# A change to a kernel

A Trainium2 kernel in raw Bass. Each change is traced through the code before it is run; then its result is given, and at the end why.

## The inputs

From the reference program:

~~~python
kernel_name = 'mk_adaln_ffn_d2_seqx_r4_9c569e'
~~~

The reference program's inputs, by name, type and shape:

~~~text
x: float32 [8, 256, 256]
itok_B_0_8: int32 [8]
itok_B_0_6: int32 [8]
L0_cond_W1: float32 [10, 256, 64]
L0_cond_b1: float32 [10, 64]
L0_cond_W2: float32 [10, 64, 256]
L0_cond_b2: float32 [10, 256]
L0_cond_gamma: float32 [10, 256]
L0_cond_beta: float32 [10, 256]
L0_ffn_w1: float32 [1024, 256]
L0_ffn_conv_w: float32 [1024, 1, 3]
L0_ffn_conv_b: float32 [1024]
L0_ffn_w2: float32 [256, 1024]
L1_cond_down_w: float32 [8, 256, 128]
L1_cond_down_b: float32 [8, 128]
L1_cond_up_w: float32 [8, 128, 256]
L1_cond_up_b: float32 [8, 256]
L1_cond_ln_g: float32 [8, 256]
L1_cond_ln_b: float32 [8, 256]
L1_ffn_router_weight: float32 [16, 256]
L1_ffn_router_bias: float32 [16]
L1_ffn_w_gate: float32 [16, 128, 256]
L1_ffn_w_up: float32 [16, 128, 256]
L1_ffn_w_down: float32 [16, 256, 128]
~~~

## The kernel

This version passes the check below. Parts that the changes do not touch are left out, as marked.

~~~python
from contextlib import ExitStack
import concourse.bass as bass
from concourse import mybir
ALU = mybir.AluOpType
ACT = mybir.ActivationFunctionType
AX_X = mybir.AxisListType.X
F32 = mybir.dt.float32
BF16 = mybir.dt.bfloat16
I32 = mybir.dt.int32
U32 = mybir.dt.uint32
P = 128
MAGIC = 1.5 * 2.0 ** 23
# ... lines 13 to 15 left out
GROUPS, GROUPS_KEPT, TOP_K = 4, 2, 4
NEG_INF = -1e9
ROUTED_SCALE = 2.5
def build(nc, x, xT, id0, id1, l0_w1, l0_b1, l0_w2b2, l0_gamma, l0_beta, w1T, conv, w2T,
          l1_down, l1_down_b, l1_up, l1_up_b, l1_gamma, l1_beta, routerT, router_bias,
          gate_upT, downT, out, sent, done):
    NB, S, D = x.shape
    TOK = NB * S
    NT = TOK // P
    TB = S // P
    DK = D // P
    A0 = l0_w1.shape[2]
    A1 = l1_down.shape[2]
    F = w1T.shape[1]
    FC = F // P
    NP = FC // 2
    E = routerT.shape[1]
# ... lines 33 to 49 stand in the diff
            return ctx.enter_context(nc.semaphore(name))
        p_pair = [ps(f"p_pair{n}", 512) for n in range(2)]
        p_tok = ps("p_tok", 2048)
        p_a = ps("p_a", 512)
        p_c = ps("p_c", 512)
        ident = sb("ident", [P, P])
        ones = sb("ones", [P, P])
        ones_b = sb("ones_b", [P, P], BF16)
        before = sb("before", [P, P], BF16)
        ternary1 = sb("ternary1", [P, DK, F], BF16)
# ... lines 60 to 69 left out
        xs = sb("xs", [P, NT, D])
        xTb = [sb(f"xTb{n}", [P, DK, S]) for n in range(2)]
# ... lines 72 to 79 stand in the diff
        mv_a = sb("mv_a", [P, TB, 2])
        rstd_a = sb("rstd_a", [P, TB])
# ... lines 82 to 100 stand in the diff
        yk = sb("yk", [P, TB, D])
        bn_c = sb("bn_c", [P, TB, 6])
        mv_c = sb("mv_c", [P, TB, 2])
        rstd_c = sb("rstd_c", [P, TB])
        xf = sb("xf", [P, TB, D])
        xfT = sb("xfT", [P, DK, S])
# ... lines 107 to 127 left out
        mask_b = sb("mask_b", [P, NT, E], BF16)
# ... lines 129 to 132 left out
        dest = sb("dest", [P, NT, TOP_K], I32)
        token = sb("token", [P, NT])
        lower = sb("lower", [P, GT, TOP_K, TOP_K])
# ... lines 136 to 170 stand in the diff
        s_p0 = [sem(f"s_p0_{n}") for n in range(2)]
        s_p1 = [sem(f"s_p1_{n}") for n in range(2)]
        s_dve = sem("s_dve")
        s_wsum = sem("s_wsum"); s_wtot = sem("s_wtot"); s_wscale = sem("s_wscale"); s_wround = sem("s_wround"); s_wclip = sem("s_wclip"); s_tern = sem("s_tern")
# ... lines 175 to 178 left out
        s_sT = sem("s_sT"); s_q2 = sem("s_q2"); s_zb = sem("s_zb"); s_zbT = sem("s_zbT")
        s_q2T = sem("s_q2T"); s_y2 = sem("s_y2"); s_x1 = sem("s_x1")
        s_x1b = sem("s_x1b"); s_x1T = sem("s_x1T"); s_x1Te = sem("s_x1Te"); s_zk = sem("s_zk")
        s_zr = sem("s_zr"); s_yk = sem("s_yk"); s_mvc = sem("s_mvc"); s_rsc = sem("s_rsc")
        s_xf = sem("s_xf"); s_xfT = sem("s_xfT"); s_xfTe = sem("s_xfTe"); s_rows = sem("s_rows")
        s_lgp = sem("s_lgp"); s_lg = sem("s_lg"); s_pool = sem("s_pool")
        s_score = sem("s_score"); s_route = sem("s_route"); s_mask = sem("s_mask"); s_pre = sem("s_pre"); s_dest = sem("s_dest")
# ... lines 186 to 195 stand in the diff
        N_P0 = 6 * 16
# ... lines 197 to 200 left out
        def registers(eng, table, first, count, most):
            return nc.values_load_multi_w_load_instructions(
                table[0:1, bass.ds(first, count)], engines=(eng.engine,), min_val=0, max_val=most,
                skip_runtime_bounds_check_because="the chip keeps what is loaded within these bounds")[1]
# ... lines 205 to 210 stand in the diff
        def run_group(stage, b, *part):
            for h, (_, hi) in enumerate(ROUTE):
                if b == hi - 1:
                    stage(h, *part)
# ... lines 215 to 217 left out
        def pe_pairs(m):
# ... lines 219 to 230 stand in the diff
        @block.sync
        def _(sp):
# ... lines 233 to 272 left out
            for i in range(4, NB + 3):
                if i < NB:
                    load_layer0(i)
                    n = E // (NB - 4)
                    part = slice((i - 4) * n, (i - 3) * n)
                    sp.dma_start(gate_up[:, part], gate_upT[part].rearrange("e (k p) n -> p e k n", p=P)).then_inc(s_ew, 16)
# ... lines 279 to 312 stand in the diff
            chain = [0]
            def link(ins):
                chain[0] += 1
                ins.then_inc(s_pool, 1)
                pool.wait_ge(s_pool, chain[0])
# ... lines 318 to 325 left out
            pool.affine_select(out=ident[:], in_=ident[:], compare_op=ALU.not_equal, fill=1.0, base=0,
                               pattern=[[-1, P]], channel_multiplier=1).then_inc(s_ident, 1)
            link(pool.memset(before[:], 0.0))
            pool.affine_select(out=before[:], in_=before[:], compare_op=ALU.is_ge, fill=1.0, base=0,
                               pattern=[[-1, P]], channel_multiplier=1).then_inc(s_ident, 1)
# ... lines 331 to 336 left out
            for n, p in enumerate(PE_PAIRS):
                for c in range(2):
                    for k in range(3):
                        pool.tensor_scalar(diag[:, n, c, k, :], ident[:], convs[:, 2 * p + c, k:k + 1], None,
                                           ALU.mult).then_inc(s_diag, 1)
            pool.iota(iota_e[:], pattern=[[1, E]], base=0, channel_multiplier=0,
                      allow_small_or_imprecise_dtypes=True).then_inc(s_iota, 1)
            pool.iota(iota_region[:], pattern=[[REGION, E]], base=0, channel_multiplier=0,
# ... lines 345 to 352 stand in the diff
            def rstd(b, mv, out_, ready, signal):
                pool.wait_ge(ready, b + 1)
                link(pool.tensor_scalar(out_[:], mv[:, :, 1], LN_EPS, None, ALU.add))
                pool.tensor_tensor(out_[:], out_[:], half[:, 0:TB], op=ALU.pow).then_inc(signal, 1)
            def residual_and_bias(b):
                pool.wait_ge(s_x1, TB * (b + 1))
                pool.wait_ge(s_p1[b % 2], N_P1 * seq(b))
                if b:
                    pool.wait_ge(s_yk, b)
                for j in range(TB):
                    ins = pool.tensor_tensor(x1b[:, j, :], xs[:, TB * b + j, :], bup[b % 2][:], op=ALU.add)
                ins.then_inc(s_x1b, 1)
            def send(h, k):
                lo, hi = tiles_of(h)
# ... lines 367 to 369 left out
                pool.wait_ge(s_dest, h + 1)
                pool.wait_ge(s_rows, t + 1)
                for c in range(TOP_K):
                    pool.indirect_dma_start(
# ... lines 374 to 395 stand in the diff
        def _(pe):
# ... lines 397 to 401 left out
            p_tok_use = {"sequence": None, "places": 0}
# ... lines 403 to 500 left out
            def normed_by_width(b):
                pe.wait_ge(s_xf, b + 1)
                for k in range(DK):
                    for j in range(TB):
                        ins = pe.transpose(p_c[:, k * S + j * P:k * S + (j + 1) * P], xf[:, j, k * P:(k + 1) * P], ident[:])
                ins.then_inc(s_xfT, 1)
            def logits(b):
                pe.wait_ge(s_xfTe, b + 1)
                if b == 0:
                    pe.wait_ge(s_small, 32)
                for j in range(TB):
                    for k in range(DK):
                        ins = pe.matmul(p_c[:, j * E:(j + 1) * E], xfT[:, k, j * P:(j + 1) * P], router[:, k, :],
                                        start=k == 0, stop=k == DK - 1)
                ins.then_inc(s_lgp, 1)
            def places(h):
# ... lines 517 to 544 stand in the diff
                run(logits, i - 5)
# ... lines 546 to 553 left out
                run(adapter1_hidden, i - 4)
# ... lines 555 to 573 stand in the diff
                pe.wait_ge(e_xTc, n + 1)
                if n >= 2:
                    pe.wait_ge(e_h, n - 1)
                for k in range(DK):
                    ins = pe.matmul(p_tok[:, n % 2 * 512:n % 2 * 512 + 2 * HI], xTe[n % 2][:, k, :],
                                    gate_up[:, bass.ds(e, 1), k, :], start=k == 0, stop=k == DK - 1)
                ins.then_inc(e_gu, 1)
            def hidden_by_width(n):
# ... lines 582 to 609 stand in the diff
                    if k in (1, 3):
# ... lines 611 to 615 left out
        def _(act):
            def copy(o, i_):
                return act.activation(o, i_, ACT.Copy)
# ... lines 619 to 695 left out
            def normed_by_width(b):
                act.wait_ge(s_xfT, b + 1)
                copy(xfT[:].rearrange("p k t -> p (k t)"), p_c[:, :]).then_inc(s_xfTe, 1)
            def normed_rows(b, j):
                act.wait_ge(s_xf, b + 1)
                t = TB * b + j
                if t >= RT:
                    act.wait_ge(s_sent[t % RT], t // RT * TOP_K * 16)
                copy(rows[:, t % RT, :, 0:D], xf[:, j:j + 1, :].to_broadcast([P, TOP_K, D])).then_inc(s_rows, 1)
            def scores(h):
                lo, hi = tiles_of(h)
                act.wait_ge(s_lg, ROUTE[h][1])
# ... lines 708 to 714 stand in the diff
                    weight_round(0, w1f)
# ... lines 716 to 735 left out
                    weight_integers(1, w2f, ternary2)
# ... lines 737 to 758 stand in the diff
                if b in PE_SUMS:
# ... lines 760 to 769 left out
        def _(dve):
            chain = [0]
            def mark(ins):
                chain[0] += 1
                ins.then_inc(s_dve, 1)
                return chain[0]
            def link(ins):
                dve.wait_ge(s_dve, mark(ins))
# ... lines 778 to 796 left out
            def norm(x_, y, o, mv, rs, ga, be):
# ... lines 798 to 801 left out
                for j in range(TB):
                    ins = dve.scalar_tensor_tensor(o[:, j, :], y[:, j, :], rs[:, j:j + 1], be[:], ALU.mult, ALU.add)
# ... lines 804 to 836 left out
            def conv_sides(b, p):
# ... lines 838 to 845 left out
                for c in range(2):
                    ch = 2 * p + c
                    dve.wait_ge(s_dve, marks[c])
                    ins = dve.scalar_tensor_tensor(cb[m % 2][:, c, :], gb[m % 2][:, c, 2:S + 2], convs[:, ch, 2:3],
# ... lines 850 to 863 left out
            def adapter1_stats(b):
                dve.wait_ge(s_yk, b + 1)
                if b:
                    dve.wait_ge(s_rsc, b)
                stats(p_c, bn_c, mv_c, s_mvc)
            def adapter1_norm(b):
                dve.wait_ge(s_rsc, b + 1)
                if b:
                    dve.wait_ge(s_xfT, b)
                    dve.wait_ge(s_rows, TB * b)
                norm(p_c, yk, xf, mv_c, rstd_c, ga1[b % 2], be1[b % 2]).then_inc(s_xf, 1)
            def keep_logits(b):
                dve.wait_ge(s_lgp, b + 1)
                dve.tensor_copy(lg[:, TB * b:TB * b + TB, :].rearrange("p t e -> p (t e)"),
                                p_c[:, 0:TB * E]).then_inc(s_lg, 1)
            routed = (score, choice, g_sum, g_gt, g_ge, g_first, g_rank, g_mask, g_pen, masked, top8, idx8,
                      onehot, picked, wk, wsum)
            def choose(h):
                lo, hi = tiles_of(h)
                n_t = hi - lo
                (score_, choice_, g_sum_, g_gt_, g_ge_, g_first_, g_rank_, g_mask_, g_pen_, masked_, top8_, idx8_,
                 onehot_, picked_, wk_, wsum_) = (a[:, 0:n_t] for a in routed)
# ... lines 886 to 892 stand in the diff
                dve.tensor_tensor(g_hi[:, 0:n_g], four[:, :, :, 0], four[:, :, :, 1], ALU.max)
                link(dve.tensor_tensor(g_two[:, 0:n_g], four[:, :, :, 0], four[:, :, :, 1], ALU.add))
# ... lines 895 to 907 left out
                def wide(a):
                    return a.rearrange("p t (g a) -> p (t g) a", a=1).to_broadcast([P, n_g, per])
                flat = masked_.rearrange("p t (g a) -> p (t g) a", g=GROUPS)
# ... lines 911 to 933 left out
                dve.scalar_tensor_tensor(wk_, wk_, ROUTED_SCALE, wsum_.rearrange("p (t a) -> p t a", a=1).to_broadcast(
                    [P, n_t, TOP_K]), ALU.mult, ALU.mult).then_inc(s_route, 1)
            def destinations(h):
# ... lines 937 to 942 stand in the diff
                        dve.wait_ge(s_sent[t % RT], t // RT * TOP_K * 16)
                for t in range(lo, hi):
                    if t == lo or t % RT == 0:
                        to = min(hi, (t // RT + 1) * RT)
                        r = slice(t % RT, t % RT + to - t)
# ... lines 948 to 991 stand in the diff
                    weight_sums()
                run(adapter0_stats, i)
                if i == 0:
                    weight_means()
# ... lines 996 to 1002 stand in the diff
                    weight_clip(1, w2f)
# ... lines 1004 to 1006 left out
                run(keep_logits, i - 4)
                run(hidden_scales, i - 2, 0)
# ... lines 1009 to 1041 stand in the diff
                dve.wait_ge(s_planes[0][b], 32)
                mine = xs[:, TB * b:TB * b + TB, :].rearrange("p j d -> p (j d)")
# ... lines 1044 to 1052 left out
def kernel(**inputs):
# ... lines 1054 to 1058 left out
    F, D = i["L0_ffn_w1"].shape
    conv = _np.concatenate([i["L0_ffn_conv_w"][:, 0, :], i["L0_ffn_conv_b"][:, None]], axis=1)
    E = i["L1_ffn_w_gate"].shape[0]
    NB, S, _ = i["x"].shape
# ... lines 1063 to 1089 left out
    args = [nc.dram_tensor(k, v.shape, _mybir.dt.from_np(v.dtype), kind="ExternalInput").ap() for k, v in arrays.items()]
    args.append(nc.dram_tensor("out_0", i["x"].shape, f32, kind="ExternalOutput").ap())
    args.append(nc.dram_tensor("sent", (E * (NB * S + 128) + 128, D + 2), f32, kind="Internal").ap())
    args.append(nc.dram_tensor("done", (4 * NB * S, D), f32, kind="Internal").ap())
# ... lines 1094 to 1096 left out
~~~

## The check

Each version is built for the chip and then run in the instruction-level simulator with its race detector on. The run must end, and the outputs must be finite and agree with the reference within bounds. A version can fail by a data race, a semaphore race, a deadlock, NaN or inf, wrong values, a read of memory that it has not written, or a refusal by the build. The simulator fills memory that was never written with NaN and refuses most reads of bytes that still belong to an earlier tile.

## Change 1, to the kernel above

~~~diff
--- before.py
+++ after.py
@@ -33,17 +33,25 @@
     HI = downT.shape[0]
     ROW = sent.shape[1]
     REGION = TOK + P
-    ROUTE = [(0, 2), (2, 4), (4, 6), (6, 7), (7, 8)]
+    ROUTE = [(0, 3), (3, 5), (5, 7), (7, 8)]
     GT = max(TB * (hi - lo) for lo, hi in ROUTE)
     PE_PAIRS = (3,)
     RT = 8
     assert A1 == P and HI == P and TB == 2 and DK == 2 and ROUTE[-1][1] == NB
-    LIVE = (TOP_K * TOK + E * (P - 1)) // P
-    RING = 8
-    TILES = (LIVE + RING - 1) // RING * RING
+    EARLY_GROUPS = 2
+    EARLY = (TOP_K * S * ROUTE[EARLY_GROUPS - 1][1] - E * (P - 1)) // P
+    TILES = (TOP_K * TOK + E * (P - 1)) // P
+    LATE = TILES - EARLY
+    BATCH = 8
+    XR, YR, BACK = 14, 24, 8
+    assert EARLY % BATCH == 0 and EARLY <= YR
     with ExitStack() as ctx:
         def sb(name, shape, dt=F32):
             return ctx.enter_context(nc.sbuf_tensor(name, shape, dt))
+        halves = {}
+        def pair(name, cols):
+            halves[name] = sb(name, [P, 2 * cols])
+            return [halves[name][:, n * cols:(n + 1) * cols] for n in range(2)]
         def ps(name, cols):
             return ctx.enter_context(nc.psum_tensor(name, [P, cols], F32))
         def sem(name):
@@ -72,8 +80,8 @@
         w1b = [sb(f"w1b{n}", [P, DK, A0]) for n in range(2)]
         w2b = [sb(f"w2b{n}", [A0 + 1, D]) for n in range(2)]
         b1b = [sb(f"b1b{n}", [A0, 1]) for n in range(2)]
-        ga0 = [sb(f"ga0_{n}", [P, D]) for n in range(2)]
-        be0 = [sb(f"be0_{n}", [P, D]) for n in range(2)]
+        ga0 = pair("ga0", D)
+        be0 = pair("be0", D)
         hT = sb("hT", [A0 + 1, S])
         ya = sb("ya", [P, TB, D])
         bn_a = sb("bn_a", [P, TB, 6])
@@ -82,19 +90,19 @@
         q1 = sb("q1", [P, 4, TB])
         za = sb("za", [P, TB, D])
         qT = [sb(f"qT{n}", [P, DK, S], BF16) for n in range(2)]
-        deq_bc = [sb(f"deq_bc{n}", [P, S]) for n in range(2)]
+        deq_bc = pair("deq_bc", S)
         gb = [sb(f"gb{n}", [P, 2, S + 2]) for n in range(2)]
         cb = [sb(f"cb{n}", [P, 2, S]) for n in range(2)]
         sbuf_s = [sb(f"act{n}", [P, FC, S]) for n in range(2)]
         q2 = sb("q2", [P, 4, TB])
         zb = sb("zb", [P, TB, F])
         q2T = sb("q2T", [P, FC, S], BF16)
-        wdn = [sb(f"wdn{n}", [P, DK, A1]) for n in range(2)]
-        wup = [sb(f"wup{n}", [P, D]) for n in range(2)]
+        wdn = [a.rearrange("p (k n) -> p k n", k=DK) for a in pair("wdn", DK * A1)]
+        wup = pair("wup", D)
         bdn = [sb(f"bdn{n}", [P, 1]) for n in range(2)]
-        bup = [sb(f"bup{n}", [P, D]) for n in range(2)]
-        ga1 = [sb(f"ga1_{n}", [P, D]) for n in range(2)]
-        be1 = [sb(f"be1_{n}", [P, D]) for n in range(2)]
+        bup = pair("bup", D)
+        ga1 = pair("ga1", D)
+        be1 = pair("be1", D)
         x1b = sb("x1b", [P, TB, D])
         x1T = sb("x1T", [P, DK, S])
         zk = sb("zk", [P, S])
@@ -136,35 +144,40 @@
         rank = sb("rank", [P, GT, TOP_K])
         home_f = sb("home_f", [P, GT, TOP_K])
         rows = sb("rows", [P, RT, TOP_K, ROW])
+        def flat(a):
+            return a.rearrange("p a b -> p (a b)")
         pad = sb("pad", [P, ROW])
-        cnt = sb("cnt", [1, 4, E])
+        cnt = sb("cnt", [1, 2, E])
         cnt_i = sb("cnt_i", [1, E], I32)
+        t_cnt = sb("t_cnt", [1, 5, E])
+        taken = sb("taken", [1, E + 1])
+        ends = sb("ends", [1, E])
         zrow = sb("zrow", [1, E])
-        tj = sb("tj", [1, TILES])
-        t_mask, t_prod = (sbuf_s[n][0:1, :, :].rearrange("a c t -> a (c t)")[:, 0:TILES * E].rearrange(
-            "a (t e) -> a t e", e=E) for n in range(2))
-        t_f = sb("t_f", [1, 3, TILES])
+        tj = sb("tj", [1, LATE])
+        t_mask, t_prod = (flat(a[:]).bitcast(F32)[0:1, 0:LATE * E].rearrange("a (t e) -> a t e", e=E) for a in (ternary1, q2T))
+        t_f = sb("t_f", [1, 3, LATE])
         t_e = sb("t_e", [1, TILES], I32)
         t_row = sb("t_row", [1, TILES], I32)
-        t_left = sb("t_left", [1, TOP_K, RING])
-        t_done = sb("t_done", [1, TOP_K * RING], I32)
+        t_left = sb("t_left", [1, TOP_K, BACK])
+        t_done = sb("t_done", [1, TOP_K * BACK], I32)
         spare = sb("spare", [P, TB * D])
-        xr = [sbuf_s[n // 4][:, 2 * (n % 4):2 * (n % 4) + 2, :].rearrange("p a b -> p (a b)")[:, 0:ROW] for n in range(RING)]
-        yr = [zb[:, n // 4, (n % 4) * D:(n % 4 + 1) * D] for n in range(RING)]
+        LAST = TB * D
+        zk_, spare_ = zk[:], spare[:]
+        xr = [flat(sbuf_s[n // 7][:])[:, n % 7 * ROW:(n % 7 + 1) * ROW] for n in range(XR)]
+        y_homes = [flat(zb[:]), *(flat(a[:]) for a in (*cb, *xTb, *gb, x1b)), spare_]
+        yr = [a[:, n * D:(n + 1) * D] for a in y_homes for n in range(a.shape[1] // D)]
         xTe = [x1T[:, :, n * P:(n + 1) * P] for n in range(2)]
-        sg = [yk[:, n, 0:HI] for n in range(2)]
+        sg = [zk_[:, n * HI:(n + 1) * HI] for n in range(2)]
         he = [ya[:, n, 0:HI] for n in range(2)]
         hTe = [za[:, n, 0:HI] for n in range(2)]
-        home = sb("home", [P, RING], I32)
-        def flat(a):
-            return a.rearrange("p a b -> p (a b)")
-        LAST = TB * D
+        home = sb("home", [P, YR], I32)
+        assert len(yr) == YR
         rows_f = rows[:].rearrange("p t k d -> p (t k d)")
         planes = [[rows_f[:, (k * NB + b) * LAST:(k * NB + b + 1) * LAST] for b in range(NB)] for k in range(2)]
         planes.append([flat(a[:]).bitcast(F32)[:, h * LAST:(h + 1) * LAST] for a in (ternary1, ternary2, q2T) for h in range(2)]
-                      + [flat(a[:]) for a in cb])
-        planes.append([flat(a[:])[:, 0:LAST] for a in (*xTb, *gb, x1b, xf, xfT)] + [spare[:]])
-        PE_SUMS = (NB - 2, NB - 1)
+                      + [halves[n][:] for n in ("ga0", "be0")])
+        planes.append([halves[n][:] for n in ("bup", "wup", "ga1", "be1", "wdn", "deq_bc")] + [flat(a[:]) for a in (xf, xfT)])
+        PE_SUMS = (NB - 3, NB - 2, NB - 1)
         s_const = sem("s_const"); s_ident = sem("s_ident"); s_iota = sem("s_iota")
         s_w1 = sem("s_w1"); s_w2 = sem("s_w2"); s_small = sem("s_small"); s_conv_w = sem("s_conv_w"); s_ew = sem("s_ew")
         s_x = [sem(f"s_in{n}") for n in range(2)]
@@ -186,10 +199,11 @@
         s_cnt = sem("s_cnt"); s_table = sem("s_table"); s_padr = sem("s_padr")
         s_sent = [sem(f"s_sent{n}") for n in range(RT)]
         s_pad = sem("s_pad")
-        s_xr = [sem(f"s_xr{n}") for n in range(RING)]
-        s_back = [sem(f"s_back{n}") for n in range(RING)]
+        s_xr = [sem(f"s_xr{n}") for n in range(XR)]
+        s_back = [sem(f"s_back{n}") for n in range(BACK)]
         e_xT = sem("e_xT"); e_xTc = sem("e_xTc"); e_gu = sem("e_gu"); e_sg = sem("e_sg")
-        e_h = sem("e_h"); e_hT = sem("e_hT"); e_hTc = sem("e_hTc"); e_y = sem("e_y"); e_yc = sem("e_yc")
+        e_h = sem("e_h"); e_hT = sem("e_hT"); e_hTc = sem("e_hTc"); e_y = sem("e_y")
+        e_ya = sem("e_ya"); e_yc = sem("e_yc")
         e_home = sem("e_home")
         s_planes = [[sem(f"s_planes{h}_{b}") for b in range(NB)] for h in range(2)]
         s_sum = sem("s_sum"); s_psum = sem("s_psum"); s_psumc = sem("s_psumc"); s_out = sem("s_out")
@@ -205,6 +219,19 @@
         def held(eng, table, first, count, most):
             return nc.values_load_multi_w_load_instructions(
                 table[0:1, bass.ds(first, count)], engines=(eng.engine,), min_val=0, max_val=most)[1]
+        def wait_loaded(eng, n):
+            eng.wait_ge(s_xr[n % XR], 16 * (n // XR + 1))
+        def wait_out(eng, n):
+            if n < EARLY:
+                eng.wait_ge(e_ya, n + 1)
+            else:
+                eng.wait_ge(e_yc, n - EARLY + 1)
+        def wait_back(eng, n):
+            eng.wait_ge(s_back[n % BACK], 16 * (n // BACK + 1))
+        def hT_place(n):
+            if n < EARLY:
+                return p_pair[n % 2][:, 2 * P:3 * P]
+            return (p_a, p_c)[n % 2][:, 0:P]
         def run(stage, b, *part):
             if 0 <= b < NB:
                 stage(b, *part)
@@ -219,12 +246,13 @@
             return m + 1 - side_pairs(m)
         def tiles_of(h):
             return TB * ROUTE[h][0], TB * ROUTE[h][1]
-        def send_padding(eng, first):
+        def send_padding(eng):
             eng.wait_ge(s_padr, 1)
+            eng.dma_start(sent[E * REGION:E * REGION + P, :], pad[:]).then_inc(s_pad, 16)
             eng.wait_ge(s_cnt, 1)
-            for e, c in enumerate(registers(eng, cnt_i, 0, E, TOK)):
-                if e % 2 == first:
-                    eng.dma_start(sent[bass.ds(c + e * REGION, P), :], pad[:]).then_inc(s_pad, 16)
+            for first in range(0, E, BATCH):
+                for e, c in enumerate(registers(eng, cnt_i, first, BATCH, TOK)):
+                    eng.dma_start(sent[bass.ds(c + (first + e) * REGION, P), :], pad[:]).then_inc(s_pad, 16)
         w1f = zb[:, :, :].rearrange("p a b -> p (a b)")
         w2f = sbuf_s[1][:, :, :].rearrange("p a b -> p (a b)")
         block = ctx.enter_context(nc.Block())
@@ -279,34 +307,41 @@
                     sp.dma_start(down[:, part], downT[:, part]).then_inc(s_ew, 16)
                 if 2 <= i - 3:
                     load_layer1(i - 3)
-            sp.wait_ge(s_padr, 1)
-            sp.dma_start(sent[E * REGION:E * REGION + P, :], pad[:]).then_inc(s_pad, 16)
-            send_padding(sp, 0)
             def load_tile(n, row):
-                u = n % RING
-                if n >= RING:
-                    sp.wait_ge(e_home, n - RING + 1)
-                sp.dma_start(xr[u], sent[bass.ds(row, P), :]).then_inc(s_xr[u], 16)
+                if n >= XR:
+                    sp.wait_ge(e_home, n - XR + 1)
+                sp.dma_start(xr[n % XR], sent[bass.ds(row, P), :]).then_inc(s_xr[n % XR], 16)
+            def tile_rows(first):
+                return enumerate(registers(sp, t_row, first, min(BATCH, TILES - first), E * REGION), first)
             sp.wait_ge(s_table, 2)
-            first = registers(sp, t_row, 0, RING, E * REGION)
+            sp.wait_ge(s_sT, TB * NB)
+            for u in range(RT):
+                sp.wait_ge(s_sent[u], (TB * ROUTE[EARLY_GROUPS - 1][1] - u + RT - 1) // RT * TOP_K * 16)
+            for first in range(0, EARLY, BATCH):
+                for n, row in tile_rows(first):
+                    if n == EARLY - 2:
+                        send_padding(sp)
+                    load_tile(n, row)
+            sp.wait_ge(s_table, 4)
             sp.wait_ge(s_pad, 16 * (E + 1))
-            for n in range(RT):
-                sp.wait_ge(s_sent[n], NT // RT * TOP_K * 16)
-            for n, row in enumerate(first):
-                load_tile(n, row)
-            for g in range(1, TILES // RING):
-                for u, row in enumerate(registers(sp, t_row, g * RING, RING, E * REGION)):
-                    load_tile(g * RING + u, row)
-            sp.wait_ge(s_table, 3)
+            for u in range(RT):
+                sp.wait_ge(s_sent[u], NT // RT * TOP_K * 16)
+            counts = []
+            for first in range(EARLY, TILES, BATCH):
+                for n, row in tile_rows(first):
+                    if n == TILES - XR:
+                        sp.wait_ge(s_table, 5)
+                        counts = [held(sp, t_done, k * BACK, BACK, 16 * (TILES // BACK + 1)) for k in range(TOP_K)]
+                    load_tile(n, row)
             for k in range(TOP_K):
-                for u, count in enumerate(held(sp, t_done, k * RING, RING, 16 * (TILES // RING))):
+                for u, count in enumerate(counts[k]):
                     sp.wait_ge(s_back[u], count)
                 for b in range(NB):
                     sp.dma_start(planes[k][b].rearrange("p (j d) -> p j d", j=TB),
                                  done[k * TOK + b * S:k * TOK + (b + 1) * S, :].rearrange("(j p) d -> p j d", p=P)
                                  ).then_inc(s_planes[k // 2][b], 16)
-            for u in range(RING):
-                sp.wait_ge(s_back[u], 16 * (TILES // RING))
+            for n in range(TILES - BACK, TILES):
+                wait_back(sp, n)
             sp.wait_ge(s_out, 16 * NB)
         @block.gpsimd
         def _(pool):
@@ -345,8 +380,9 @@
                       allow_small_or_imprecise_dtypes=True).then_inc(s_iota, 1)
             pool.iota(token[:], pattern=[[P, NT]], base=0, channel_multiplier=1,
                       allow_small_or_imprecise_dtypes=True).then_inc(s_iota, 1)
-            pool.iota(tj[:], pattern=[[1, TILES]], base=0, channel_multiplier=0,
+            pool.iota(tj[:], pattern=[[1, LATE]], base=0, channel_multiplier=0,
                       allow_small_or_imprecise_dtypes=True).then_inc(s_iota, 1)
+            pool.memset(taken[:], 0.0).then_inc(s_iota, 1)
             link(pool.memset(pad[:], 0.0))
             pool.iota(pad[:, D:D + 1].bitcast(I32), pattern=[[0, 1]], base=TOK * TOP_K,
                       channel_multiplier=1).then_inc(s_padr, 1)
@@ -374,22 +410,37 @@
                         out=sent[:, :], in_=rows[:, t % RT, c, :], in_offset=None,
                         out_offset=bass.IndirectOffsetOnAxis(ap=dest[:, t, c:c + 1], axis=0),
                     ).then_inc(s_sent[t % RT], 16)
-            for i in range(NB + 7):
+            for i in range(NB + 2):
+                run_group(send, i - 6, 0)
+                run_group(send, i - 7, 3)
+                run(residual_and_bias, i - 4)
+                run_group(send, i - 6, 1)
+                run_group(send, i - 7, 4)
+                run(rstd, i - 4, mv_c, rstd_c, s_mvc, s_rsc)
                 run_group(send, i - 6, 2)
-                run_group(send, i - 7, 1)
-                run(residual_and_bias, i - 4)
-                run_group(send, i - 7, 3)
-                run_group(send, i - 6, 0)
-                run(rstd, i - 4, mv_c, rstd_c, s_mvc, s_rsc)
+                run_group(send, i - 7, 5)
                 run(rstd, i, mv_a, rstd_a, s_mva, s_rsa)
+            send(1, 0)
+            residual_and_bias(NB - 2)
+            send(1, 1)
+            rstd(NB - 2, mv_c, rstd_c, s_mvc, s_rsc)
+            send(1, 2)
+            residual_and_bias(NB - 1)
+            send(1, 3)
+            rstd(NB - 1, mv_c, rstd_c, s_mvc, s_rsc)
+            for k in range(4):
+                send(2, k)
+            for k in range(2):
+                send(3, k)
             last_slot = pool.to_reg(TOK * TOP_K - 1)
             def give_back(n):
-                u = n % RING
-                pool.wait_ge(e_yc, n + 1)
+                wait_out(pool, n)
+                if n >= BACK:
+                    wait_back(pool, n - BACK)
                 pool.indirect_dma_start(
-                    out=done[:, :], in_=yr[u], in_offset=None,
-                    out_offset=bass.IndirectOffsetOnAxis(ap=home[:, u:u + 1], axis=0),
-                    bounds_check=last_slot, oob_is_err=False).then_inc(s_back[u], 16)
+                    out=done[:, :], in_=yr[n % YR], in_offset=None,
+                    out_offset=bass.IndirectOffsetOnAxis(ap=home[:, n % YR:n % YR + 1], axis=0),
+                    bounds_check=last_slot, oob_is_err=False).then_inc(s_back[n % BACK], 16)
             for n in range(TILES):
                 give_back(n)
         @block.tensor
@@ -517,28 +568,35 @@
                 lo, hi = tiles_of(h)
                 n = hi - lo
                 pe.wait_ge(s_mask, h + 1)
-                pe.wait_ge(s_x1, TB * p_tok_use["sequence"] + 1)
-                p_tok_use["places"] = h + 1
-                pe.matmul(p_tok[:, 0:n * E], before[:], mask_b[:, lo:hi, :], start=True, stop=False,
+                if h < EARLY_GROUPS:
+                    out_ = p_tok
+                    pe.wait_ge(s_x1, TB * p_tok_use["sequence"] + 1)
+                    p_tok_use["places"] = h + 1
+                else:
+                    out_ = p_a
+                    pe.wait_ge(s_deq, NB)
+                    pe.wait_ge(s_dest, h)
+                pe.matmul(out_[:, 0:n * E], before[:], mask_b[:, lo:hi, :], start=True, stop=False,
                           skip_group_check=True)
                 for t in range(hi - 1):
                     first = max(t + 1, lo)
-                    ins = pe.matmul(p_tok[:, (first - lo) * E:n * E], ones_b[:],
+                    ins = pe.matmul(out_[:, (first - lo) * E:n * E], ones_b[:],
                                     mask_b[:, t:t + 1, :].to_broadcast([P, hi - first, E]),
                                     start=False, stop=t == hi - 2, skip_group_check=True)
-                if hi == NT:
-                    for t in range(NT):
-                        ins = pe.matmul(p_tok[:, n * E:n * E + E], ones_b[:], mask_b[:, t, :],
-                                        start=t == 0, stop=t == NT - 1)
+                if h == EARLY_GROUPS - 1 or hi == NT:
+                    for t in range(hi):
+                        ins = pe.matmul(out_[:, n * E:n * E + E], ones_b[:], mask_b[:, t, :],
+                                        start=t == 0, stop=t == hi - 1)
                 ins.then_inc(s_pre, 1)
-            for i in range(NB + 6):
+            for i in range(NB + 4):
                 run(adapter0_out, i - 1)
                 if i == 1:
                     weight_sums()
                 run(ffn_out, i - 4, 0)
                 run(quant_by_channel, i - 4, 1)
                 run(conv_pair, i - 3, 3)
-                run_group(places, i - 6)
+                if i - 6 < ROUTE[EARLY_GROUPS - 1][1]:
+                    run_group(places, i - 6)
                 run(normed_by_width, i - 5)
                 run(ffn_out, i - 4, 1)
                 run(up_pair, i - 2, 1)
@@ -555,19 +613,16 @@
                 run(quant_by_channel, i - 3, 0)
                 run(adapter1_out, i - 4)
                 run(up_pair, i - 1, 0)
-            pe.wait_ge(s_ew, 2 * (NB - 4) * 16)
-            pe.wait_ge(s_table, 1)
             tile_expert = {}
-            def experts(g):
-                for u, e in enumerate(registers(pe, t_e, g * RING, RING, E - 1)):
-                    tile_expert[g * RING + u] = e
+            def experts(first):
+                for u, e in enumerate(registers(pe, t_e, first, min(BATCH, TILES - first), E - 1)):
+                    tile_expert[first + u] = e
             def x_by_width(n):
-                u = n % RING
-                pe.wait_ge(s_xr[u], 16 * (n // RING + 1))
+                wait_loaded(pe, n)
                 if n >= 2:
                     pe.wait_ge(e_xTc, n - 1)
                 for k in range(DK):
-                    ins = pe.transpose(p_pair[n % 2][:, k * P:(k + 1) * P], xr[u][:, k * P:(k + 1) * P], ident[:])
+                    ins = pe.transpose(p_pair[n % 2][:, k * P:(k + 1) * P], xr[n % XR][:, k * P:(k + 1) * P], ident[:])
                 ins.then_inc(e_xT, 1)
             def gate_and_up(n):
                 e = tile_expert[n]
@@ -582,28 +637,48 @@
                 pe.wait_ge(e_h, n + 1)
                 if n >= 2:
                     pe.wait_ge(e_hTc, n - 1)
-                pe.transpose((p_a, p_c)[n % 2][:, 0:P], he[n % 2], ident[:]).then_inc(e_hT, 1)
+                if n == EARLY:
+                    pe.wait_ge(s_dest, len(ROUTE))
+                    pe.wait_ge(s_lg, NB)
+                pe.transpose(hT_place(n), he[n % 2], ident[:]).then_inc(e_hT, 1)
             def expert_out(n):
                 e = tile_expert.pop(n)
                 pe.wait_ge(e_hTc, n + 1)
                 if n >= 2:
-                    pe.wait_ge(e_yc, n - 1)
+                    wait_out(pe, n - 2)
                 pe.matmul(p_tok[:, 1024 + n % 2 * 512:1024 + n % 2 * 512 + D], hTe[n % 2],
                           down[:, bass.ds(e, 1), :], start=True, stop=True).then_inc(e_y, 1)
-            experts(0)
-            x_by_width(0)
-            for n in range(TILES + 2):
-                if n + 1 < TILES:
-                    x_by_width(n + 1)
-                if n < TILES:
-                    gate_and_up(n)
-                if n % RING == RING // 2 and n + RING < TILES + RING // 2:
-                    experts(n // RING + 1)
-                if 1 <= n <= TILES:
-                    hidden_by_width(n - 1)
-                if n >= 2:
-                    expert_out(n - 2)
-            pe.wait_ge(e_yc, TILES)
+            def start_experts():
+                pe.wait_ge(s_ew, 2 * (NB - 4) * 16)
+                pe.wait_ge(s_table, 1)
+                experts(0)
+                pe.wait_ge(s_dest, EARLY_GROUPS)
+                pe.wait_ge(s_x1, TB * NB)
+                x_by_width(0)
+            def steps(first, to):
+                for n in range(first, to):
+                    if n + 1 < TILES:
+                        x_by_width(n + 1)
+                    if n < TILES:
+                        gate_and_up(n)
+                    if n % BATCH == BATCH // 2 and n + BATCH // 2 < TILES:
+                        if n + BATCH // 2 == EARLY:
+                            pe.wait_ge(s_table, 3)
+                        experts(n + BATCH // 2)
+                    if 1 <= n <= TILES:
+                        hidden_by_width(n - 1)
+                    if n >= 2:
+                        expert_out(n - 2)
+            start_experts()
+            steps(0, 1)
+            places(2)
+            normed_by_width(NB - 1)
+            steps(1, 3)
+            logits(NB - 1)
+            steps(3, 6)
+            places(3)
+            steps(6, TILES + 2)
+            wait_out(pe, TILES - 1)
             for n, b in enumerate(PE_SUMS):
                 terms = [xs[:, TB * b:TB * b + TB, :].rearrange("p j d -> p (j d)"), *(planes[k][b] for k in range(TOP_K))]
                 for k, term in enumerate(terms):
@@ -708,7 +783,28 @@
                 if h:
                     act.wait_ge(s_route, h)
                 act.activation(score[:, 0:hi - lo, :], lg[:, lo:hi, :], ACT.Sigmoid).then_inc(s_score, 1)
-            for i in range(NB + 5):
+            def x_copy(n):
+                act.wait_ge(e_xT, n + 1)
+                if n >= 2:
+                    act.wait_ge(e_gu, n - 1)
+                copy(xTe[n % 2], p_pair[n % 2][:, 0:D].rearrange("p (k t) -> p k t", k=DK)).then_inc(e_xTc, 1)
+            def gate(n):
+                act.wait_ge(e_gu, n + 1)
+                if n >= 2:
+                    act.wait_ge(e_h, n - 1)
+                act.activation(sg[n % 2], p_tok[:, n % 2 * 512:n % 2 * 512 + HI], ACT.Silu).then_inc(e_sg, 1)
+            def out_copy(n):
+                act.wait_ge(e_y, n + 1)
+                copy(yr[n % YR], p_tok[:, 1024 + n % 2 * 512:1024 + n % 2 * 512 + D]).then_inc(e_ya, 1)
+            def steps(first, to):
+                for n in range(first, to):
+                    if n + 1 < TILES:
+                        x_copy(n + 1)
+                    if n < TILES:
+                        gate(n)
+                    if 0 <= n - 2 < EARLY:
+                        out_copy(n - 2)
+            for i in range(NB + 3):
                 run(conv_centre, i - 2, 2)
                 run(adapter0_relu, i)
                 if i == 0:
@@ -737,22 +833,16 @@
                 run(adapter1_x, i - 3)
                 run(hidden_round, i - 2, 0)
                 run(adapter1_relu, i - 3)
-            send_padding(act, 1)
-            def x_copy(n):
-                act.wait_ge(e_xT, n + 1)
-                if n >= 2:
-                    act.wait_ge(e_gu, n - 1)
-                copy(xTe[n % 2], p_pair[n % 2][:, 0:D].rearrange("p (k t) -> p k t", k=DK)).then_inc(e_xTc, 1)
-            def gate(n):
-                act.wait_ge(e_gu, n + 1)
-                if n >= 2:
-                    act.wait_ge(e_h, n - 1)
-                act.activation(sg[n % 2], p_tok[:, n % 2 * 512:n % 2 * 512 + HI], ACT.Silu).then_inc(e_sg, 1)
+            normed_rows(NB - 2, 0)
+            normed_rows(NB - 2, 1)
             x_copy(0)
-            for n in range(TILES):
-                if n + 1 < TILES:
-                    x_copy(n + 1)
-                gate(n)
+            steps(0, 1)
+            normed_by_width(NB - 1)
+            steps(1, 3)
+            scores(3)
+            normed_rows(NB - 1, 0)
+            normed_rows(NB - 1, 1)
+            steps(3, TILES + 2)
             def store(b):
                 act.dma_start(out[b].rearrange("(j p) d -> p j d", p=P), xs[:, TB * b:TB * b + TB, :]).then_inc(s_out, 16)
             for b in range(NB):
@@ -886,7 +976,7 @@
                 n_g = n_t * GROUPS
                 dve.wait_ge(s_score, h + 1)
                 if h == 0:
-                    dve.wait_ge(s_iota, 4)
+                    dve.wait_ge(s_iota, 5)
                     dve.wait_ge(s_small, 32)
                 link(dve.tensor_tensor(choice_, score_, rbias[:].rearrange("p (a e) -> p a e", a=1).to_broadcast([P, n_t, E]), ALU.add))
                 four = choice_.rearrange("p t (g a b) -> p (t g) a b", g=GROUPS, a=2)
@@ -937,6 +1027,7 @@
                 lo, hi = tiles_of(h)
                 n_t = hi - lo
                 onehot_, picked_, pos_, dest_ = (a[:, 0:n_t] for a in (onehot, picked, pos, dest_f))
+                places = p_tok if h < EARLY_GROUPS else p_a
                 dve.wait_ge(s_route, h + 1)
                 for t in range(lo, hi):
                     if t >= RT:
@@ -948,44 +1039,92 @@
                         mark(dve.tensor_copy(rows[:, r, :, D + 1], wk[:, t - lo:to - lo, :]))
                         mark(dve.tensor_copy(rows[:, r, :, D].bitcast(I32), home_f[:, t - lo:to - lo, :]))
                 dve.wait_ge(s_pre, h + 1)
+                if h == EARLY_GROUPS - 1:
+                    mark(dve.tensor_copy(cnt[:, 0, :], places[0:1, n_t * E:n_t * E + E]))
                 if hi == NT:
-                    expert_counts()
-                link(dve.tensor_tensor(pos_, p_tok[:, 0:n_t * E].rearrange("p (t e) -> p t e", t=n_t),
+                    mark(dve.tensor_copy(cnt[:, 1, :], places[0:1, n_t * E:n_t * E + E]))
+                    dve.tensor_copy(cnt_i[:], places[0:1, n_t * E:n_t * E + E]).then_inc(s_cnt, 1)
+                link(dve.tensor_tensor(pos_, places[:, 0:n_t * E].rearrange("p (t e) -> p t e", t=n_t),
                                        iota_region[:].rearrange("p (a e) -> p a e", a=1).to_broadcast([P, n_t, E]), ALU.add))
                 link(dve.tensor_tensor(picked_, onehot_, pos_.rearrange("p t (a e) -> p t a e", a=1).to_broadcast(
                     [P, n_t, TOP_K, E]), ALU.mult))
                 link(dve.tensor_reduce(dest_, picked_, AX_X, ALU.add))
                 dve.tensor_copy(dest[:, lo:hi, :], dest_).then_inc(s_dest, 1)
-            def expert_counts():
-                lo, hi = tiles_of(-1)
-                mark(dve.tensor_copy(cnt[:, 0, :], p_tok[0:1, (hi - lo) * E:(hi - lo) * E + E]))
-                dve.tensor_copy(cnt_i[:], p_tok[0:1, (hi - lo) * E:(hi - lo) * E + E]).then_inc(s_cnt, 1)
-            def tile_list():
-                link(dve.tensor_scalar(cnt[:, 1, :], cnt[:, 0, :], 1.0 / P, 0.5 - 0.5 / P, ALU.mult, ALU.add))
-                link(dve.tensor_scalar(cnt[:, 1, :], cnt[:, 1, :], MAGIC, None, ALU.add))
-                link(dve.tensor_scalar(cnt[:, 1, :], cnt[:, 1, :], MAGIC, None, ALU.subtract))
-                dve.tensor_scalar(cnt[:, 3, :], cnt[:, 1, :], -float(P), float(REGION), ALU.mult, ALU.add)
-                link(dve.tensor_tensor_scan(cnt[:, 2, :], cnt[:, 1, :], zrow[:], 0.0, ALU.add, ALU.add))
-                full = [1, TILES, E]
-                link(dve.tensor_tensor(t_mask, tj[:].rearrange("p (t a) -> p t a", a=1).to_broadcast(full),
-                                       cnt[:, 2:3, :].to_broadcast(full), ALU.is_ge))
-                link(dve.tensor_reduce(t_f[:, 0, :], t_mask, AX_X, ALU.add))
-                dve.tensor_scalar(t_e[:], t_f[:, 0, :], float(E - 1), None, ALU.min).then_inc(s_table, 1)
-                link(dve.tensor_tensor(t_prod, t_mask, cnt[:, 3:4, :].to_broadcast(full), ALU.mult))
-                link(dve.tensor_reduce(t_f[:, 1, :], t_prod, AX_X, ALU.add))
-                link(dve.scalar_tensor_tensor(t_f[:, 1, :], tj[:], float(P), t_f[:, 1, :], ALU.mult, ALU.add))
-                link(dve.tensor_scalar(t_f[:, 1, :], t_f[:, 1, :], float(E * REGION), None, ALU.min))
-                dve.tensor_copy(t_row[:], t_f[:, 1, :]).then_inc(s_table, 1)
-                ends = cnt[:, 2, E - TOP_K:E].rearrange("p (k a) -> p k a", a=1).to_broadcast([1, TOP_K, RING])
-                link(dve.tensor_tensor(t_left[:], ends, tj[:, 0:RING].rearrange("p (a u) -> p a u", a=1).to_broadcast(
-                    [1, TOP_K, RING]), ALU.subtract))
-                link(dve.tensor_scalar(t_left[:], t_left[:], 1.0 / RING, 0.5 - 0.5 / RING, ALU.mult, ALU.add))
-                link(dve.tensor_scalar(t_left[:], t_left[:], MAGIC, None, ALU.add))
-                dve.tensor_scalar(t_done[:], t_left[:].rearrange("p k u -> p (k u)"), MAGIC, 16.0,
-                                  ALU.subtract, ALU.mult).then_inc(s_table, 1)
-            for i in range(NB + 5):
+            def tile_list(late):
+                size = LATE if late else EARLY
+                at = slice(EARLY, TILES) if late else slice(0, EARLY)
+                tiles, total, jump, under, over = (t_cnt[:, n, :] for n in range(5))
+                mask_, prod_, found, row_ = t_mask[:, 0:size], t_prod[:, 0:size], t_f[:, 0, 0:size], t_f[:, 1, 0:size]
+                half_up = 0.5 - 0.5 / P
+                link(dve.tensor_scalar(tiles, cnt[:, int(late), :], 1.0 / P, half_up if late else -half_up, ALU.mult, ALU.add))
+                link(dve.tensor_scalar(tiles, tiles, MAGIC, None, ALU.add))
+                link(dve.tensor_scalar(tiles, tiles, MAGIC, None, ALU.subtract))
+                if late:
+                    mark(dve.tensor_tensor(under, taken[:, 1:E + 1], taken[:, 0:E], ALU.subtract))
+                    link(dve.tensor_tensor(tiles, tiles, taken[:, 0:E], ALU.subtract))
+                    link(dve.tensor_tensor(under, under, tiles, ALU.subtract))
+                    mark(dve.tensor_scalar(jump, under, float(P), float(REGION), ALU.mult, ALU.add))
+                    mark(dve.tensor_scalar(over[:, 0:1], taken[:, 0:1], float(P), None, ALU.mult))
+                else:
+                    mark(dve.tensor_scalar(jump, tiles, -float(P), float(REGION), ALU.mult, ALU.add))
+                link(dve.tensor_tensor_scan(total, tiles, zrow[:], 0.0, ALU.add, ALU.add))
+                full = [1, size, E]
+                def wide(a):
+                    return a.rearrange("p (a e) -> p a e", a=1).to_broadcast(full)
+                link(dve.tensor_tensor(mask_, tj[:, 0:size].rearrange("p (t a) -> p t a", a=1).to_broadcast(full),
+                                       wide(total), ALU.is_ge))
+                link(dve.tensor_reduce(found, mask_, AX_X, ALU.add))
+                dve.tensor_scalar(t_e[:, at], found, float(E - 1), None, ALU.min).then_inc(s_table, 1)
+                link(dve.tensor_tensor(prod_, mask_, wide(jump), ALU.mult))
+                link(dve.tensor_reduce(row_, prod_, AX_X, ALU.add))
+                link(dve.scalar_tensor_tensor(row_, tj[:, 0:size], float(P), row_, ALU.mult, ALU.add))
+                if late:
+                    dve.tensor_scalar(t_row[:, at], row_, over[:, 0:1], float(E * REGION), ALU.add, ALU.min).then_inc(s_table, 1)
+                    wide_ends = total[:, E - TOP_K:E].rearrange("p (k a) -> p k a", a=1).to_broadcast([1, TOP_K, BACK])
+                    link(dve.tensor_tensor(t_left[:], wide_ends, tj[:, 0:BACK].rearrange("p (a u) -> p a u", a=1).to_broadcast(
+                        [1, TOP_K, BACK]), ALU.subtract))
+                    link(dve.tensor_scalar(t_left[:], t_left[:], 1.0 / BACK, EARLY / BACK + 0.5 - 0.5 / BACK, ALU.mult, ALU.add))
+                    link(dve.tensor_scalar(t_left[:], t_left[:], MAGIC, None, ALU.add))
+                    dve.tensor_scalar(t_done[:], t_left[:].rearrange("p k u -> p (k u)"), MAGIC, 16.0,
+                                      ALU.subtract, ALU.mult).then_inc(s_table, 1)
+                else:
+                    dve.tensor_scalar(t_row[:, at], row_, float(E * REGION), None, ALU.min).then_inc(s_table, 1)
+                    mark(dve.tensor_scalar(over, total, float(EARLY), None, ALU.min))
+                    link(dve.tensor_tensor(under, total, tiles, ALU.subtract))
+                    link(dve.tensor_scalar(under, under, float(EARLY), None, ALU.min))
+                    link(dve.tensor_tensor(taken[:, 0:E], over, under, ALU.subtract))
+            def hidden(n):
+                dve.wait_ge(e_sg, n + 1)
+                wait_loaded(dve, n)
+                if n >= 2:
+                    dve.wait_ge(e_hT, n - 1)
+                dve.scalar_tensor_tensor(he[n % 2], sg[n % 2], xr[n % XR][:, D + 1:D + 2],
+                                         p_tok[:, n % 2 * 512 + HI:n % 2 * 512 + 2 * HI], ALU.mult, ALU.mult).then_inc(e_h, 1)
+                if n >= YR:
+                    wait_back(dve, n - YR)
+                dve.tensor_copy(home[:, n % YR:n % YR + 1], xr[n % XR][:, D:D + 1].bitcast(I32)).then_inc(e_home, 1)
+            def hidden_copy(n):
+                dve.wait_ge(e_hT, n + 1)
+                if n >= 2:
+                    dve.wait_ge(e_y, n - 1)
+                dve.tensor_copy(hTe[n % 2], hT_place(n)).then_inc(e_hTc, 1)
+            def out_copy(n):
+                dve.wait_ge(e_y, n + 1)
+                dve.tensor_copy(yr[n % YR], p_tok[:, 1024 + n % 2 * 512:1024 + n % 2 * 512 + D]).then_inc(e_yc, 1)
+            def steps(first, to):
+                for n in range(first, to):
+                    if n < TILES:
+                        hidden(n)
+                    if 1 <= n <= TILES:
+                        hidden_copy(n - 1)
+                    if n - 2 >= EARLY:
+                        out_copy(n - 2)
+            for i in range(NB + 3):
                 run(dequant_pair, i - 2, 3)
-                run_group(choose, i - 5)
+                if i - 5 < ROUTE[EARLY_GROUPS - 1][1]:
+                    run_group(choose, i - 5)
+                if i == ROUTE[EARLY_GROUPS - 1][1] + 5:
+                    tile_list(False)
                 run(adapter1_stats, i - 4)
                 run(conv_sides, i - 2, 2)
                 if i == 0:
@@ -996,7 +1135,8 @@
                 run(hidden_residual, i - 3, 0)
                 run(adapter1_norm, i - 4)
                 run(dequant_pair, i - 1, 0)
-                run_group(destinations, i - 5)
+                if i - 5 < ROUTE[EARLY_GROUPS - 1][1]:
+                    run_group(destinations, i - 5)
                 run(adapter0_norm, i)
                 if i == 0:
                     weight_clip(0, w1f)
@@ -1009,33 +1149,19 @@
                 run(dequant_pair, i - 1, 2)
                 run(conv_sides, i - 1, 1)
                 run(hidden_scales, i - 2, 1)
-            tile_list()
-            def hidden(n):
-                u = n % RING
-                dve.wait_ge(e_sg, n + 1)
-                dve.wait_ge(s_xr[u], 16 * (n // RING + 1))
-                if n >= 2:
-                    dve.wait_ge(e_hT, n - 1)
-                dve.scalar_tensor_tensor(he[n % 2], sg[n % 2], xr[u][:, D + 1:D + 2],
-                                         p_tok[:, n % 2 * 512 + HI:n % 2 * 512 + 2 * HI], ALU.mult, ALU.mult).then_inc(e_h, 1)
-                if n >= RING:
-                    dve.wait_ge(s_back[u], 16 * (n // RING))
-                dve.tensor_copy(home[:, u:u + 1], xr[u][:, D:D + 1].bitcast(I32)).then_inc(e_home, 1)
-            def hidden_copy(n):
-                dve.wait_ge(e_hT, n + 1)
-                if n >= 2:
-                    dve.wait_ge(e_y, n - 1)
-                dve.tensor_copy(hTe[n % 2], (p_a, p_c)[n % 2][:, 0:P]).then_inc(e_hTc, 1)
-            def out_copy(n):
-                dve.wait_ge(e_y, n + 1)
-                dve.tensor_copy(yr[n % RING], p_tok[:, 1024 + n % 2 * 512:1024 + n % 2 * 512 + D]).then_inc(e_yc, 1)
-            for n in range(TILES + 2):
-                if n < TILES:
-                    hidden(n)
-                if 1 <= n <= TILES:
-                    hidden_copy(n - 1)
-                if n >= 2:
-                    out_copy(n - 2)
+            choose(2)
+            adapter1_stats(NB - 1)
+            adapter1_norm(NB - 1)
+            destinations(2)
+            steps(0, 2)
+            keep_logits(NB - 1)
+            steps(2, 5)
+            choose(3)
+            steps(5, 8)
+            destinations(3)
+            steps(8, 11)
+            tile_list(True)
+            steps(11, TILES + 2)
             for b in range(NB):
                 if b in PE_SUMS:
                     continue
~~~

### Trace

1. Hunks in order.
- 33: ROUTE becomes four groups; adds EARLY, LATE, BATCH, XR, YR, BACK and `pair`.
- 72/82: ga0, be0, deq_bc, wdn, wup, bup, ga1, be1 become halves of one tensor each.
- 136: `t_mask`/`t_prod` move from `sbuf_s` to `ternary1`/`q2T`; new `t_cnt`, `taken`, xr, yr, sg, home and planes; unused `ends`.
- 186/205: s_xr gets 14, s_back 8, e_ya is new; wait helpers and `hT_place`.
- 219, 279: padding goes to SP alone; SP loads 24 early tiles, then 55 late ones.
- 345, 374: s_iota reaches 5; Pool sends are re-ordered, and `give_back` gains a wait.
- 517–582: PE places into p_a for groups 2 and 3; experts interleave with the last sequence.
- 708/737: ACT interleaves its steps and copies out early tiles.
- 886–1009: DVE gets `tile_list(False)` at one trip of the main loop and `tile_list(True)` in the experts.

2. Sizes. NB=8, S=256, TB=2, DK=2 and D=256 give TOK=2048 and NT=16. The choice over 4 groups viewed as `(g a b)` with a=2, b=2 suggests E=16. EARLY = (4·256·5 − 16·127)//128 = 3088//128 = 24; 24%8=0 and 24≤YR. TILES = 10224//128 = 79 and LATE = 55. Both asserts hold.

3. Do the views fit? F=1024 (FC=8) is consistent with zb giving 8 homes: 8 + cb 4 + xTb 4 + gb 4 (516//256=2 each) + x1b 2 + spare 2 = 24 = YR. For xr, 7·258 = 1806 ≤ 2048. `t_mask` takes 55·16 = 880 fp32 words, and ternary1 holds 2·1024 bf16 = 1024 words. `t_prod` has 1024 words in q2T. Plane halves are 512 columns. Shapes close.

4. Can the new SP order deadlock? SP loads tiles 0..21, then at n=22 `send_padding(sp)` waits s_cnt. Tile 21 waits `e_home >= 8`. DVE reaches e_home 8 in `steps(5, 8)`, then `destinations(3)` raises s_cnt. That needs s_pre=4 from PE `places(3)`, issued after `steps(3, 6)`, whose `s_mask` 4 comes from `choose(3)` after DVE `steps(2, 5)`. Score 4 comes from ACT after its `steps(1, 3)`. The chain moves forward. DVE `steps(8, 11)` needs tiles 8..10, already loaded. `tile_list(True)` gives s_table 3, which PE awaits at n=20 (20+4=24), and 4, which SP awaits. No cycle is visible.

5. Does the Pool queue block these? `send(3, k)` needs s_dest 4, and `give_back(0)` follows. Tile output needs no return before n=24, since the first reuse is `if n >= YR: wait_back(dve, n - YR)`. Tile 24 waits for the return of tile 0, and Pool has by then passed its sends. The new wait in `give_back`, `wait_back(pool, n - BACK)`, keeps one DMA per semaphore in flight, which answers the shared-semaphore warning.

6. When does the early list run? `if i == ROUTE[EARLY_GROUPS - 1][1] + 5` is i=10, the last trip of DVE `range(NB + 3)`. Its inputs: `destinations(1)` ran at i=9 (b=4) and marked `cnt[:, 0, :]`. The following `link`s of that function wait on a later s_dve count, so cnt is visible. `taken` is cleared by Pool, and `dve.wait_ge(s_iota, 5)` covers it. The operands are legal.

7. Where does it write? `mask_` lies in ternary1, row 0. Is ternary1 still being read? It carries the up projection. DVE at i=9 ran `dequant_pair(7, 3)` on trip i-2, so the last `up_pair(7, ·)` products had been evacuated; those matmuls were complete. Ternary1 is free.

8. `prod_` lies in q2T, row 0: 24·16 = 384 fp32 words = bf16 elements 0..767, the blocks k=0,1,2 of `[P, FC, S]`. Is q2T free at DVE i=10? There is only one q2T. Its producers for sequence b follow this order: DVE `hidden_scales(b)` at trip b+2, ACT `hidden_round(b)`, PE `quant_by_channel(b)`, evacuation into q2T, PE `ffn_out(b)`, DVE `hidden_residual(b)` at trip b+3. For b=7: scales run at i=9 (part 1 is the last line of that trip), and `hidden_residual(7, 0)` runs at i=10 after the call of `tile_list(False)`.

9. Same question from PE. PE runs `quant_by_channel(i - 3, 0)` with b=7 late in trip 10, and `ffn_out(7, 0)`, `quant_by_channel(7, 1)`, `ffn_out(7, 1)` in trip 11 of `range(NB + 4)`. So q2T must take and keep sequence 7 between DVE's last scales and its residual, exactly where the tile list stands. Whichever half part 0 denotes, tokens 0..127 of each k or channels 0..3, it includes elements of row 0 in blocks 0..2.

10. Does any printed wait order the two? `tile_list(False)` has only `link` and `mark` on s_dve, and nothing on s_q2T, s_zbT or s_y2. Before it, DVE's trip 9 waits cover sequence 6 (`hidden_residual(6, 0)`), not 7. Could the evacuation be DVE's own and so in queue order? The DVE trip leaves out three lines, 1004–1006; the missing `dequant_pair` part 1, `conv_sides` part 0 and `hidden_residual` part 1 would account for them, so the evacuation is most likely on ACT. The function bodies are left out. Even on DVE it would land before or after t_prod without sparing the values PE reads, unless it came wholly after. The SBUF note gives no arbitration of such sharing; the overview calls unsynced concurrent access to the same memory a real hazard.

11. What would follow? The DVE multiply writes elements 0..767 of row 0 and the reduce reads them, while another engine stores sequence 7's integers there and PE reads them. That is a write/write and read/write pair with nothing between. If the stores happened earlier, sequence 7's projection would take garbage in row 0.

12. Is the late list exposed alike? `tile_list(True)` runs after DVE `steps(8, 11)`. PE waited `pe.wait_ge(s_x1, TB * NB)` before the first expert tile, and DVE's own e_sg waits inherit that, so ffn_out(7) is over. planes[2] into ternary1/q2T are loaded after `s_table, 5`. It closes.

13. Other new aliases, briefly. xr in sbuf_s: SP waits `s_sT, TB * NB`, which appears to be the end of its transposed reads. sg in zk: `adapter1_out(7)` reads zk on PE before `start_experts` in program order, and ACT `gate(0)` follows e_gu. p_a for places: waits `s_deq, NB` and `s_dest, h`; `hT_place` leaves p_a and p_c until n=24, with waits s_dest 4 and s_lg 8. p_pair columns 256..383 share a bank with the x transposes; `gate_and_up` waits e_xTc, yet `x_by_width(n+2)` on PE may write the bank while DVE copies hT(n). PE at step n+1 issues `x_by_width(n+2)` before `hidden_by_width(n)`, and at step n+2 `x_by_width(n+3)` uses the other bank. At step n+3, `x_by_width(n+4)` follows `expert_out(n)`, which waited e_hTc. ACT `x_copy(n+2)` reads that bank, and `gate_and_up(n+2)` waits for it only after `hidden_by_width(n)` was issued. The transpose for hT(n) may then meet ACT's read, a second possible bank conflict in the early stage.

14. Weighing: the q2T scratch use stands on the main schedule with no visible ordering, and p_pair shares a bank among PE, ACT and DVE without a wait. Both point to a data race, met before any wrong value is compared. The left-out evacuation lines are the remaining doubt. The forecast is a race report.

Verdict before the run: it fails with a data race (chance of passing: 14 in 100).

### Result

The version failed with a data race.

~~~text
RaceCondition: Single-core race (core 0)
WRITE(q2T) without proper synchronization with prior op READ(q2T) which is PE instruction #778, but this WRITE is only synchronized with PE instructions through #759.
Prior Instruction I-3414 :  PE Matmult wait:S[s_tern]>=2 out=[dt.float32@p_tok_set:[[2048, 128], [1, 256]]] in=[dt.bfloat16@ternary2_set:[[2048, 128], [1, 256]], dt.bfloat16@q2T_set:[[2048, 128], [1, 128]]] start_tensor_calc=True stop_tensor_calc=False tile_size=(128, 128) tile_position=(0, 0) 
Current Instruction I-8172 : DVE TensorTensor out=[dt.float32@q2T_set:[[1024, 1], [1, 384]]] in=[dt.float32@ternary1_set:[[1024, 1], [1, 384]], dt.float32@t_cnt_set+32:[[80, 1], [0, 24], [1, 16]]] op=AluOpType.mult  update:S[s_dve]++1
~~~

## Trying a fix

Steps 8 to 10 found this. DVE I-8172 is the `prod_` multiply of `tile_list(False)`, 24·16 = 384 words of q2T; PE #778 (I-3414) is a `ternary2` product reading q2T, while DVE is ordered only through #759. The call must follow PE's last such read.

~~~diff
--- before.py
+++ after.py
@@ -1124,6 +1124,4 @@
                 if i - 5 < ROUTE[EARLY_GROUPS - 1][1]:
                     run_group(choose, i - 5)
-                if i == ROUTE[EARLY_GROUPS - 1][1] + 5:
-                    tile_list(False)
                 run(adapter1_stats, i - 4)
                 run(conv_sides, i - 2, 2)
@@ -1152,4 +1150,5 @@
             choose(2)
             adapter1_stats(NB - 1)
+            tile_list(False)
             adapter1_norm(NB - 1)
             destinations(2)
~~~

`adapter1_stats(NB - 1)` waits `s_yk` 8, likely raised by PE's `adapter1_out(7)`, which follows every `ffn_out(7)` in PE order. Nothing before that wait needs `s_table`, and the list still precedes `destinations(2)`, so no cycle appears. q2T and ternary1 are then both free. The remaining risk is a fault that the first one hid, such as the p_pair bank of step 13 or another new alias over left-out code. Chance of passing: 72 in 100.

The patched version failed with a data race.

~~~text
PsumBankConflict: PSUM bank conflict (core 0): PE WRITE(p_pair0) and the earlier Activation READ(p_pair0) both use PSUM bank 0, partitions 0-31, and nothing orders them: the earlier instruction is Activation instruction #209 and engine PE is only synchronized with Activation instructions through #207. Two engines may not access one 2048-byte PSUM bank within the same 32-partition quadrant at the same time, reads included and whether or not their bytes overlap (here partitions 0-127 on Activation and 0-127 on PE): the bank is one single-ported RAM per partition and the hardware does not arbitrate. On trn2 the NEFF runs to completion and NRT reports TRAINIUM_NC_ERROR_TYPE_PSUM_COLLISION (NRT_EXEC_COMPLETED_WITH_ERR, code 1004), a colliding read can return corrupted data and a colliding Activation or DVE write is mostly dropped; measured for every pairing of a PE write, an Activation read or write and a DVE read or write in one block, clean across quadrants and across banks. Order the two with a semaphore wait, or put them on different banks. (neuron-cc's scheduler fences such pairs, in
~~~

### A second try, on top of the first

The q2T race is gone; a hidden one shows. The message, cut in its last bracket, sets a PE write of p_pair0 against Activation #209, with PE ordered through #207. From `gate(0)`, ACT's order is that gate, `normed_by_width(7)`, `x_copy(2)`: likely #207, #208, #209. PE step 1 issues `x_by_width(2)`, then `hidden_by_width(0)`, whose `e_h` 1 covers only `gate(0)`. The change's `hT_place` put early hT(n) at columns 256 to 383, in the bank where `x_copy(n+2)` reads columns 0 to 255. Step 13 named the pair. The write needs that copy finished, so it waits for `e_xTc` n+3. The same wait puts DVE's `hidden_copy(n)` behind the ACT read, in every early tile and both banks. Moving hT back to `p_a` and `p_c` instead would meet `places` in p_a.

~~~diff
--- before.py
+++ after.py
@@ -638,4 +638,6 @@
                 if n >= 2:
                     pe.wait_ge(e_hTc, n - 1)
+                if n < EARLY:
+                    pe.wait_ge(e_xTc, n + 3)
                 if n == EARLY:
                     pe.wait_ge(s_dest, len(ROUTE))
~~~

PE has issued `x_by_width(n + 2)` before each such wait, and ACT's `x_copy(n + 2)` needs only `e_gu` n+1 besides. At n=2 it stands behind `scores(3)`, whose `s_lg` 8 comes from DVE after `steps(0, 2)`, so no cycle forms. `x_by_width(n + 4)` already follows `e_hTc` n+1 through `expert_out(n)`. A further bank pair or alias in the late stage remains possible. Chance of passing: 73 in 100.

The patched version passed the check.

The pass confirms both orderings together; no run tested the second wait alone, nor was the patched version run on a chip. It cures both faults, giving up the early list's overlap with sequence 7's last work and that of hT(n)'s transpose with `x_copy(n + 2)`. "The call must follow PE's last such read" is too strong: other scratch would also do. That `adapter1_out(7)` raises `s_yk` was a guess at left-out lines.

## Why change 1 failed

Two rules decide the case. First, scratch laid over a shared buffer must be ordered after the buffer's last earlier use on each other engine, and before its next use; the Trainium skill's architecture overview says that engines order only through semaphores. The old `tile_list()` was safe by place and by memory: it ran after the whole DVE loop and used `sbuf_s`.

On a chip (not run) the products could replace quantised values in use, so harm is possible.

Second, PSUM is guarded by bank and 32-partition quadrant, whichever columns are used. The Trainium skill's PSUM page states this rule and says that the hardware raises an error instead of arbitrating. Before the change, x transposes used `p_pair` and hT used `p_a` or `p_c`, so no bank held both. `hT_place` put them together for tiles below `EARLY`. PE's waits on `e_h` and `e_hTc` covered the expert's hidden values, but not ACT's copy of x two tiles ahead, which had just become ready to run.

The trace in hindsight. Steps 8 to 11 decided the first fault; the result bears out the sizes in step 2, where E=16 was inferred.

Step 13 is false in "`x_by_width(n+2)` on PE may write the bank while DVE copies hT(n)": PE issues that transpose before `hidden_by_width(n)`, as the step then says itself. Its other conflict, ACT's `x_copy(n+2)` against the transpose of hT(n), was real: it showed once the `q2T` race was gone.

Step 10's evacuation engine and step 13's meaning of `s_sT` rested on left-out lines. The pass of the patched version does not tell which engine evacuates.

To carry over. When a computation moves from after a pipeline loop into one of its trips, list for each scratch alias the last earlier reader or writer on every engine, its own and the DMAs included, and find the wait or drain that puts the moved code after it. Then find what keeps the buffer's next use behind the moved code. When a PSUM result moves to spare columns, do the same for every engine that uses the bank.
